# A change to a kernel

A Trainium2 kernel in Tile for eight cores. Each change is traced through the code before it is run; then its result is given, and at the end why.

## The inputs

From the reference program:

~~~python
kernel_name = 'mk_hybrid_d1_jaxref_r8_93badb'
~~~

The reference program's inputs, by name, type and shape, before any split over the cores:

~~~text
L0_attn_a_x: bfloat16 [4, 1024, 128]
L0_attn_a_Wqkv: bfloat16 [384, 128]
L0_attn_a_bqkv: bfloat16 [384]
L0_attn_a_Wo: bfloat16 [128, 128]
L0_attn_a_bo: bfloat16 [128]
L0_attn_b_W_in: bfloat16 [2, 512, 128]
L0_attn_b_conv_w: bfloat16 [2, 256, 4]
L0_attn_b_conv_b: bfloat16 [2, 256]
L0_attn_b_W_x: bfloat16 [2, 40, 256]
L0_attn_b_W_dt: bfloat16 [2, 256, 8]
L0_attn_b_b_dt: bfloat16 [2, 256]
L0_attn_b_A_log: bfloat16 [2, 256, 16]
L0_attn_b_D: bfloat16 [2, 256]
L0_attn_b_W_out: bfloat16 [2, 128, 256]
L0_ffn_gate_weight: bfloat16 [8, 128]
L0_ffn_shared_gate_up: bfloat16 [1876, 128]
L0_ffn_shared_down: bfloat16 [128, 938]
L0_ffn_experts_gate_up: bfloat16 [8, 1876, 128]
L0_ffn_experts_down: bfloat16 [8, 128, 938]
~~~

## The kernel

This version passes the check below. Parts that the changes do not touch are left out, as marked.

~~~python
import contextlib
import numpy as np
import ml_dtypes
import concourse.bass as bass
import concourse.tile as tile
from concourse import mybir
from concourse.libnrt import (
    PhysicalAddress,
    get_dma_mask_from_physical,
    logical_to_physical_core_id,
)
BF = mybir.dt.bfloat16
F32 = mybir.dt.float32
I32 = mybir.dt.int32
AF = mybir.ActivationFunctionType
ALU = mybir.AluOpType
AX = mybir.AxisListType
ET = mybir.EngineType
GROUPS = [list(range(8))]
ALL3 = ("core_a", "core_b", "hbm")
D = 128
I = 938
LAG = 3
CAP = 112
EPS = 1e-5
def input_shard_spec():
    return {
        "L0_attn_a_x": (("core_a", "core_b"), None, None),
        "L0_attn_b_W_dt": (None, "hbm", None),
        "L0_attn_b_b_dt": (None, "hbm"),
        "L0_attn_b_A_log": (None, "hbm", None),
        "L0_attn_b_D": (None, "hbm"),
        "L0_ffn_experts_gate_up": (ALL3, None, None),
        "L0_ffn_experts_down": (ALL3, None, None),
    }
def bc(ap, axis, n):
    a = ap.unsqueeze(axis)
    shape = list(a.shape)
    shape[axis] = n
    return a.to_broadcast(shape)
CB = {}
CF = {}
def _tables():
    b, f = [], []
    def add(dst, lst, name, arr):
        arr = np.asarray(arr, np.float32).reshape(128, -1)
        o = sum(a.shape[1] for a in lst)
        dst[name] = (o, o + arr.shape[1])
        lst.append(arr)
    p = np.arange(128)
    add(CB, b, "ident", np.eye(128))
    add(CB, b, "tri", (p[:, None] < p[None, :]))
    add(CB, b, "ones", np.ones((128, 128)))
    e = np.zeros((128, 248))
    e[p, 120 + p % 8] = 1.0
    add(CB, b, "esel", e)
    add(CB, b, "iota", np.tile(np.arange(CAP) - 256.0, (128, 1)))
    add(CB, b, "grp", (p[:, None] // 8 == np.arange(16)[None, :]))
    add(CB, b, "mod", (p[:, None] % 8 == np.arange(8)[None, :]))
    m = np.full((128, 64), -1e30)
    for r in range(128):
        m[r, r % 32 + 1 : r % 32 + 33] = 0.0
    m0 = m.copy()
    m0[:, :32] = -1e30
    add(CB, b, "mask", m)
    add(CF, f, "identf", np.eye(128))
    add(CF, f, "hm", (p[:, None] // 8 == np.arange(16)[None, :]))
    add(CF, f, "slot", p[:, None] - 256.0)
    tb = np.concatenate(b, 1).astype(ml_dtypes.bfloat16)
    tf = np.concatenate(f, 1).astype(np.float32)
    mk = np.stack([m0, m], 1).astype(ml_dtypes.bfloat16)
    return tb, tf, mk
def kernel(tc, ins, outs):
# ... lines 74 to 82 left out
    with es:
        P1 = es.enter_context(tc.sbuf_pool(name="persist", bufs=1))
        WK = es.enter_context(tc.sbuf_pool(name="work", bufs=2))
        PS = es.enter_context(tc.psum_pool(name="psum", bufs=2))
        def sb(shape, dt, name):
            return P1.tile(shape, dt, name=name)
        def bank(tag, shape, dt=F32, bufs=None):
            n = {"s": 2, "w": 2, "t": 1, "o": 1, "m": 2}[tag]
            return PS.tile(shape, dt, name="ps_" + tag, tag=tag, bufs=n)
# ... lines 92 to 94 left out
        def big():
            return WK.tile([128, 4096], BF, name="big", tag="big", bufs=4)
# ... lines 97 to 102 left out
        def load_ffn(eng, wn, dn, gu, dw):
            eng.dma_start(
                out=wn[0:42, 7:16:8, :], in_=gu.rearrange("(k r) d -> r k d", k=2)[896:I]
            )
            for k in range(2):
                eng.dma_start(
                    out=wn[:, 8 * k : 8 * k + 7, :],
                    in_=gu[I * k : I * k + 896, :].rearrange("(p c) d -> p c d", p=128),
                )
            eng.dma_start(out=dn[:, 0:I], in_=dw)
# ... lines 113 to 115 left out
        def load_x(k):
            nc.sync.dma_start(
                out=xb[k][:], in_=x_in[0, bass.ds(hb * 256 + 512 * k, 256), :].rearrange("(q p) d -> p q d", p=128)
            )
            nc.sync.dma_start(out=xh[k][:, 0, :], in_=x_in[0, bass.ds(hb * 224 if k == 0 else hb * 256 + 480, 32), :])
        xr = [sb([128, 2, D], BF, f"xr{k}") for k in range(2)]
        def load_xr(k):
            nc.sync.dma_start(
                out=xr[k][:], in_=x_in[0, bass.ds(hb * 256 + 512 * k, 256), :].rearrange("(p q) d -> p q d", q=2)
            )
# ... lines 126 to 145 left out
        W = ins["L0_attn_b_W_in"]
# ... lines 147 to 171 left out
        def cb(name):
            return cbt[:, CB[name][0] : CB[name][1]]
        def cf(name):
            return cft[:, CF[name][0] : CF[name][1]]
        ident, tri, ones, esel, iota = cb("ident"), cb("tri"), cb("ones"), cb("esel"), cb("iota")
        identf, hm, slot = cf("identf"), cf("hm"), cf("slot")
        mine = big()[:, 0:3072]
# ... lines 179 to 191 left out
        def transpose_ffn(wn, dn, dst, engs):
            for part in range(3):
                ps = bank("m", [128, 8, 128], BF)
                for c in range(8):
                    src = wn[:, 8 * part + c, :] if part < 2 else dn[:, c:896:7] if c < 7 else dn[:, 896:1024]
                    nc.tensor.transpose(ps[:, c, :], src, ident)
                o = dst[:, 1024 * part : 1024 * part + 1024]
                s = ps[:].rearrange("p c d -> p (c d)")
                if engs[part] == "v":
                    nc.vector.tensor_copy(o, s)
                else:
                    nc.scalar.copy(o, s)
# ... lines 204 to 235 left out
        def gate_weights():
            gateT_ = sb([128, 8], F32, "gateT")
            ps = bank("m", [128, 8, 128], BF)
            nc.tensor.transpose(ps[:, 0, 0:8], gate_n[:], ident[0:8, 0:8])
            nc.vector.tensor_copy(gateT_[:], ps[:, 0, 0:8])
            return gateT_
        def mamba_weights():
# ... lines 243 to 252 left out
            def layer(l):
# ... lines 254 to 270 left out
                for h in range(2):
                    for b in range(2):
                        nc.vector.tensor_copy(wbc[:, h, b], bc(ps[:, 3 + h, 8 + 16 * b : 24 + 16 * b], 2, 8))
                wdtT = sb([8, 128], BF, f"wdtT{l}")
                nc.vector.tensor_copy(wdtT[:], ps[0:8, 5, :])
# ... lines 276 to 289 left out
        def layernorm(x, P, n, o, split=False):
            st = WK.tile([128, 2, 6], F32, name="ln_st", bufs=3)
            mv = WK.tile([128, 2, 2], F32, name="ln_mv", bufs=3)
            rs = WK.tile([128, 2], F32, name="ln_rs", bufs=3)
            for i in range(n):
                nc.vector.bn_stats(st[:P, i, :], x[:P, i, :])
                nc.vector.bn_aggr(mv[:P, i, :], st[:P, i, :])
            marks["ln"] = nc.vector.tensor_scalar_add(rs[:P, 0:n], mv[:P, 0:n, 1], EPS).ins
            pw = nc.gpsimd.tensor_tensor(rs[:P, 0:n], rs[:P, 0:n], nhalf[:P, 0:n], ALU.pow)
            def normalize():
                for i in range(n):
                    nc.vector.tensor_scalar(o[:P, i, :], x[:P, i, :], mv[:P, i, 0:1], rs[:P, i : i + 1], ALU.subtract, ALU.mult)
            if split:
                return normalize
            normalize()
            return pw
        x1 = [sb([128, 2, D], F32, f"x1_{k}") for k in range(2)]
        xn_all = []
        for k in range(2):
            xn = WK.tile([128, 2, D], BF, name="a_xn")
            xnh = WK.tile([128, 1, D], BF, name="a_xnh")
            pw = layernorm(xb[k], 128, 2, xn)
            if k == 0:
                pw0 = layernorm(xh[k], 32, 1, xnh)
                with tc.issue_after(pw0.ins):
                    inc = cc.remote_dma_broadcast_einops(wall[:], mine, remote_sem=cc.sems[0], repeat="R p f -> S p R f")
                cc.wait_inc(cc.sems[0], inc, acquire=[wall[:]])
            else:
                pw = layernorm(xh[k], 32, 1, xnh)
            xn_all.append((xn, xnh))
        sel = sb([128, 16, 128], BF, "sel")
        vws = [
            WK.tile([128, 4, 512], BF, name="b_hs", bufs=3)[:].rearrange("p a t -> p (a t)")[:, 0:1152].rearrange(
                "p (s g a d) -> p s g a d", s=8, g=8, a=2
            )
            for _ in range(2)
        ]
        with tc.issue_after(pw.ins):
            for vw in vws:
                nc.gpsimd.memset(vw, 0.0)
                nc.gpsimd.memset(vw[0:64, :, :, 0, 8:9], 1.0)
                nc.gpsimd.memset(vw[64:128, :, :, 1, 8:9], 1.0)
            for g in range(16):
                nc.gpsimd.tensor_copy(sel[:, g, :].rearrange("p (n j) -> p n j", n=16), bc(ident[:, 8 * g : 8 * g + 8], 1, 16))
        def scale_taps(l):
            o = WK.tile([128, 4, 512], BF, name="b_hs", bufs=3)[:, 0:2, :].rearrange("p h (k d) -> p h k d", k=4)
            for h in range(2):
                nc.gpsimd.tensor_tensor(o[:, h], bc(win[:, l, h, :], 1, 4), bc(cwb[:, l, h, :], 2, 128), ALU.mult)
            return o.rearrange("p h k d -> p (h k) d")
        scaled0 = scale_taps(0)
        al = sb([128, 2, 16, 8], BF, "al")
        for l in range(2):
            nc.gpsimd.tensor_tensor(al[:, l], bc(alog[:, l, :], 2, 8), bc(cb("mod"), 1, 16), ALU.mult)
        anchors = []
        def attention(k):
            xn, xnh = xn_all[k]
            xnT = WK.tile([128, 288], BF, name="a_xnT")
            tp = bank("w", [128, 8, 128], BF)
            for q in range(2):
                nc.tensor.transpose(tp[:, q, :], xn[:, q, :], ident)
            nc.tensor.transpose(tp[:, 2, 0:32], xnh[0:32, 0, :], ident[0:32, 0:32])
            nc.vector.tensor_copy(xnT[:, 32:288], tp[:, 0:2, :].rearrange("p q d -> p (q d)"))
            nc.vector.tensor_copy(xnT[:, 0:32], tp[:, 2, 0:32])
            qps = bank("m", [128, 512])
            nc.tensor.matmul(qps[:, 0:256], lhsT=wqkvT[:, 0, :], rhs=xnT[:, 32:288], start=True, stop=True)
            qT = WK.tile([128, 256], BF, name="a_qT")
            nc.scalar.activation(qT[:], qps[:, 0:256], AF.Identity, bias=bqs[:], scale=8.0 ** -0.5)
            kps = bank("m", [128, 512])
            nc.tensor.matmul(kps[:, 0:288], lhsT=wqkvT[:, 1, :], rhs=xnT[:], start=True, stop=True)
            kT = WK.tile([128, 288], BF, name="a_kT")
            nc.scalar.activation(kT[:], kps[:, 0:288], AF.Identity, bias=bqkv[:, 1:2])
            yield
            qm = big()[:].rearrange("p (c s h i) -> p c s h i", c=4, s=8, h=4)
            for h in range(16):
                qp, h4, a = h // 8, (h // 2) % 4, h % 2
                qd = qm[:, 2 * qp + a, :, h4, :]
                qs = qT[:].rearrange("p (s i) -> p s i", s=8)
                if h4 == 3 or (h4 == 2 and qp):
                    nc.scalar.activation(qd, qs, AF.Copy, scale=hm[:, h : h + 1])
                else:
                    nc.vector.tensor_scalar_mul(qd, qs, hm[:, h : h + 1])
            for s4 in range(2):
                vps = bank("m", [128, 4, 128])
                for s in range(4):
                    s0 = 32 * (4 * s4 + s)
                    for a in range(2):
                        nc.tensor.matmul(
                            vps[64 * a : 64 * a + 64, s, :], lhsT=xnT[:, s0 : s0 + 64], rhs=wqkvT[:, 2, :], start=True, stop=True
                        )
                v5 = vps[:].rearrange("p s (g a d) -> p s g a d", g=8, a=2)
                o = vws[k][:, 4 * s4 : 4 * s4 + 4]
                cp = nc.vector.tensor_copy if s4 else nc.scalar.copy
                for a in range(2):
                    cp(o[64 * a : 64 * a + 64, :, :, a, 0:8], v5[64 * a : 64 * a + 64, :, :, a, :])
            yield
            for t in range(2):
                yps = bank("o", [128, 8, 2, 9])
                for b in range(2):
                    sp = 2 * t + b
                    S = bank("s", [128, 2, 4, 64])
                    if k == 0 and sp == 0:
                        nc.tensor.matmul(S[:, 0], lhsT=ident, rhs=bc(mask2[:, 0, :], 1, 4), start=True, stop=False, skip_group_check=True)
                        nc.tensor.matmul(
                            S[:, 1], lhsT=ident, rhs=bc(cb("mask"), 1, 4), start=False, stop=False, skip_group_check=True
                        )
                    else:
                        nc.tensor.matmul(
                            S[:].rearrange("p s q k -> p (s q) k"), lhsT=ident, rhs=bc(cb("mask"), 1, 8), start=True, stop=False, skip_group_check=True
                        )
                    for s in range(2):
                        sg = 2 * sp + s
                        for qd in range(4):
                            nc.tensor.matmul(
                                S[:, s, qd, :],
                                lhsT=qm[:, qd, sg, :, :].rearrange("p h i -> p (h i)"),
                                rhs=kT[:, 32 * sg : 32 * sg + 64],
                                start=False,
                                stop=(s == 1 and qd == 3),
                                skip_group_check=True,
                            )
                    nmx = WK.tile([128, 8], BF, name="a_mx", bufs=3)
                    Sv = S[:].rearrange("p s q k -> p (s q) k")
                    nc.vector.tensor_reduce(nmx[:], Sv, AX.X, ALU.max, negate=True)
                    nc.tensor.matmul(Sv, lhsT=ident, rhs=bc(nmx[:], 2, 64), start=False, stop=True, skip_group_check=True)
                    pb = WK.tile([128, 512], BF, name="c1")[:].rearrange("p (a b) -> p a b", a=4)
                    nc.scalar.activation(pb.rearrange("p a b -> p (a b)"), S[:].rearrange("p s q k -> p (s q k)"), AF.Exp)
                    tp = bank("w", [128, 8, 128], BF)
                    for j in range(4):
                        nc.tensor.transpose(tp[:, j, :], pb[:, j, :], ident)
                    pT = WK.tile([128, 512], BF, name="c2")[:].rearrange("p (a b) -> p a b", a=4)
                    ex = nc.scalar.copy(pT, tp[:, 0:4, :])
                    for s in range(2):
                        sg = 2 * sp + s
                        pr = 32 * (sg % 4)
                        for qp in range(2):
                            for h4 in range(4):
                                nc.tensor.matmul(
                                    yps[pr : pr + 32, 4 * qp + h4, :, :],
                                    lhsT=pT[:, 2 * s + qp, 32 * h4 : 32 * h4 + 32],
                                    rhs=vws[k][:, sg, 4 * qp + h4, :, :],
                                    start=True,
                                    stop=True,
                                )
                    yield
                rc = WK.tile([128, 16], F32, name="a_rc")
                y9 = yps[:].rearrange("p g a e -> p (g a) e")
                nc.vector.reciprocal(rc[:], y9[:, :, 8])
                yn = WK.tile([128, 16, 8], BF, name="a_yn")
                nc.vector.tensor_tensor(yn[:], y9[:, :, 0:8], bc(rc[:], 2, 8), ALU.mult)
                tp = bank("w", [128, 8, 128], BF)
                nc.tensor.transpose(tp[:, 0, :], yn[:].rearrange("p h d -> p (h d)"), ident)
                yT = WK.tile([128, 128], BF, name="a_yT")
                nc.vector.tensor_scalar_add(yT[:], tp[:, 0, :], bqkv[:, 2:3])
                ops = bank("m", [128, 2, 128])
                rows = slice(64 * t, 64 * t + 64)
                yq = yT[:].rearrange("c (p q) -> c q p", q=2)
                for q in range(2):
                    nc.tensor.matmul(ops[rows, q, :], lhsT=yq[:, q, :], rhs=wqkvT[:, 3, :], start=True, stop=False)
                    mm = nc.tensor.matmul(ops[rows, q, :], lhsT=ones[0:1, 0:64], rhs=bo_row[:], start=False, stop=True)
                last = nc.vector.tensor_add(x1[k][rows, :, :], ops[rows, :, :], xr[k][rows, :, :])
                anchors[0:] = [last.ins, mm.ins, ex.ins]
                yield
        less = sb([128, 1], F32, "less")
        nc.gpsimd.memset(less[:], -1.0)
        idle = sb([128, 1], BF, "idle")
        def moe(xin, xout, both, k, table=True, lag=2, deep=False, late=False):
            xn = WK.tile([128, 2, D], F32, name="m_xn", bufs=1)
            normalize = layernorm(xin, 128, 2, xn, split=True)
            yield
            normalize()
            yield
            tpf = bank("t", [128, 2, 128])
            for q in range(2):
                nc.tensor.transpose(tpf[:, q, :], xn[:, q, :], identf)
            yield
            xTf = WK.tile([128, 256], F32, name="m_xTf", bufs=1)
            nc.vector.tensor_copy(xTf[:], tpf[:].rearrange("p q d -> p (q d)"))
            xT = both["xT"][:, k, :]
            nc.scalar.copy(xT, tpf[:].rearrange("p q d -> p (q d)"))
            xnb = WK.tile([128, 2, D], BF, name="m_xnb", bufs=1)
            nc.scalar.copy(xnb[:], xn[:])
            yield
            lg = bank("t", [128, 2, 8])
            for q in range(2):
                nc.tensor.matmul(lg[:, q, :], lhsT=xTf[:, 128 * q : 128 * q + 128], rhs=gateT[:], start=True, stop=True)
            yield
            t8 = WK.tile([128, 2, 8], F32, name="m_t8")
            for q in range(2):
                nc.vector.max(t8[:, q, :], lg[:, q, :])
            mk = WK.tile([128, 2, 8], BF, name="m_mk")
            nc.vector.tensor_tensor(mk[:], lg[:], bc(t8[:, :, 1], 2, 8), ALU.is_ge)
            ex = WK.tile([128, 2, 8], F32, name="m_ex")
            nc.vector.tensor_tensor(ex[:], lg[:], bc(t8[:, :, 0], 2, 8), ALU.subtract)
            if table:
                nc.scalar.activation(ex[:], ex[:], AF.Exp)
                nc.scalar.activation(idle[:], ex[:, 0, 0:1], AF.Silu)
            else:
                v = WK.tile([128, 2, 8], F32, name="m_v")
                nc.scalar.activation(v[:], ex[:], AF.Silu, bias=less[:])
                nc.vector.scalar_tensor_tensor(ex[:], ex[:], -1.0, v[:], ALU.add, ALU.subtract)
                nc.vector.reciprocal(ex[:], ex[:])
                nc.vector.tensor_mul(ex[:], ex[:], v[:])
            yield
            pos = bank("t", [128, 3, 8])
            nc.tensor.matmul(pos[:, 0, :], lhsT=tri, rhs=mk[:, 0, :], start=True, stop=True)
            nc.tensor.matmul(pos[:, 1, :], lhsT=ones, rhs=mk[:, 0, :], start=True, stop=False)
            nc.tensor.matmul(pos[:, 1, :], lhsT=tri, rhs=mk[:, 1, :], start=False, stop=True)
            nc.tensor.matmul(pos[0:1, 2, :], lhsT=ones[:, 0:1], rhs=mk[:, 0, :], start=True, stop=False)
            nc.tensor.matmul(pos[0:1, 2, :], lhsT=ones[:, 0:1], rhs=mk[:, 1, :], start=False, stop=True)
            yield
            pm = both["pm"][:, 2 * k : 2 * k + 2, :]
            nc.vector.scalar_tensor_tensor(pm, pos[:, 0:2, :], -256.0, mk[:], ALU.add, ALU.mult)
            nc.vector.tensor_reduce(both["count"][:, k : k + 1], pos[0:1, 2, :], AX.X, ALU.max)
            cw = both["cw"][:, 2 * k : 2 * k + 2, :]
            def weights():
                zs = WK.tile([128, 2], F32, name="m_zs")
                nc.vector.tensor_reduce(zs[:], ex[:], AX.X, ALU.add)
                exm = WK.tile([128, 2, 8], F32, name="m_exm")
                nc.vector.tensor_mul(exm[:], ex[:], mk[:])
                den = WK.tile([128, 2], F32, name="m_den")
                nc.vector.tensor_reduce(den[:], exm[:], AX.X, ALU.add)
                nc.vector.scalar_tensor_tensor(den[:], zs[:], 1e-8, den[:], ALU.mult, ALU.add)
                nc.vector.reciprocal(den[:], den[:])
                nc.vector.tensor_tensor(cw, exm[:], bc(den[:], 2, 8), ALU.mult)
            if not late:
                weights()
            yield
            pT = bank("t", [8, 256])
            for q in range(2):
                nc.tensor.transpose(pT[:, 128 * q : 128 * q + 128], pm[:, q, :], identf)
            yield
            pTs = WK.tile([8, 256], BF, name="m_pT")
            nc.scalar.copy(pTs[:], pT[:])
            pd = tc.dram_tile([8, 256], BF, name="dram_pos")
            nc.sync.dma_start(out=pd, in_=pTs[:])
            pbc = WK.tile([128, 8, 256], BF, name="m_pbc", bufs=2)
            nc.sync.dma_start(out=pbc[0:CAP], in_=bc(pd, 0, CAP))
            G = WK.tile([128, 2, 8, CAP], BF, name="m_G", bufs=1)
            for e in range(8):
                for q in range(2):
                    nc.vector.tensor_scalar(G[:, q, e, :], iota, pm[:, q, e : e + 1], None, ALU.is_equal)
            if late:
                weights()
            yield
            xg = WK.tile([128, 8, CAP], BF, name="m_xg", bufs=2)
            for e4 in range(2):
                gp = bank("t", [128, 4, CAP])
                for j in range(4):
                    for q in range(2):
                        nc.tensor.matmul(
                            gp[:, j, :], lhsT=xnb[:, q, :], rhs=G[:, q, 4 * e4 + j, :], start=(q == 0), stop=(q == 1)
                        )
                nc.scalar.copy(xg[:, 4 * e4 : 4 * e4 + 4, :], gp[:])
                yield
            cp = bank("t", [128, 8])
            cs = WK.tile([128, 8], F32, name="m_cs")
            S = pbc
            def extras(i):
                if i == 3:
                    for e in range(8):
                        for q in range(2):
                            nc.tensor.matmul(
                                cp[0:CAP, e : e + 1], lhsT=G[:, q, e, :], rhs=cw[:, q, e : e + 1], start=(q == 0), stop=(q == 1)
                            )
                if i == 5:
                    nc.vector.tensor_copy(cs[0:CAP], cp[0:CAP])
                if i == 11:
                    nc.vector.tensor_scalar(S[0:CAP], pbc[0:CAP], slot[0:CAP], None, ALU.is_equal)
            ys = WK.tile([128, 8, 128], BF, name="m_ys", bufs=2)
            yps = {}
            def down(e, c4, h):
                Wt = wall[:, e, :]
                if e % 4 == 0 and c4 == 0:
                    yps[0] = bank("o", [128, 4, 128])
                yp = yps[0]
                for j in range(4):
                    c = 4 * c4 + j
                    nc.tensor.matmul(
                        yp[0:CAP, e % 4, :],
                        lhsT=h[:, j, :],
                        rhs=Wt[:, 2048 + 128 * c : 2176 + 128 * c],
                        start=(e % 4 == 0 and c == 0),
                        stop=(e % 4 == 3 and c == 7),
                        skip_group_check=True,
                    )
                if e % 4 == 3 and c4 == 1:
                    nc.vector.tensor_tensor(
                        ys[0:CAP, e - 3 : e + 1, :], yp[0:CAP], bc(cs[0:CAP, e - 3 : e + 1], 2, 128), ALU.mult
                    )
            queue = []
            def later(f, *a):
                queue.append((f, a))
                if len(queue) > lag:
                    f, a = queue.pop(0)
                    f(*a)
            for e in range(8):
                Wt = wall[:, e, :]
                for c4 in range(2):
                    third = deep and (2 * e + c4) % 3 == 2
                    g = bank("m" if third else "s", [128, 4, CAP])
                    u = bank("m" if third else "w", [128, 4, CAP])
                    for j in range(4):
                        c = 4 * c4 + j
                        nc.tensor.matmul(g[:, j, :], lhsT=Wt[:, 128 * c : 128 * c + 128], rhs=xg[:, e, :], start=True, stop=True)
                    for j in range(4):
                        c = 4 * c4 + j
                        nc.tensor.matmul(
                            u[:, j, :], lhsT=Wt[:, 1024 + 128 * c : 1152 + 128 * c], rhs=xg[:, e, :], start=True, stop=True
                        )
                    sg = WK.tile([128, 4, CAP], BF, name="m_sg", bufs=2)
                    nc.scalar.activation(sg[:], g[:], AF.Silu)
                    h = WK.tile([128, 4, CAP], BF, name="m_h", bufs=2)
                    nc.vector.tensor_mul(h[:], u[:], sg[:])
                    later(down, e, c4, h)
                    extras(2 * e + c4)
                    yield
            def down_shared(c2, h):
                if c2 == 0:
                    yps[1] = bank("o", [128, 2, 128])
                op = yps[1]
                for j in range(2):
                    c = 2 * c2 + j
                    for q in range(2):
                        nc.tensor.matmul(
                            op[:, q, :],
                            lhsT=h[:, j, 128 * q : 128 * q + 128],
                            rhs=wsh[:, 2048 + 128 * c : 2176 + 128 * c],
                            start=(c == 0 and q == 0),
                            stop=False,
                            skip_group_check=True,
                        )
            for c2 in range(4):
                g = bank("s", [128, 2, 256])
                u = bank("w", [128, 2, 256])
                for j in range(2):
                    c = 2 * c2 + j
                    nc.tensor.matmul(g[:, j, :], lhsT=wsh[:, 128 * c : 128 * c + 128], rhs=xT, start=True, stop=True)
                for j in range(2):
                    c = 2 * c2 + j
                    nc.tensor.matmul(u[:, j, :], lhsT=wsh[:, 1024 + 128 * c : 1152 + 128 * c], rhs=xT, start=True, stop=True)
                sg = WK.tile([128, 512], BF, name="c1")[:].rearrange("p (a b) -> p a b", a=2)
                nc.scalar.activation(sg, g[:], AF.Silu)
                h = WK.tile([128, 512], BF, name="c2")[:].rearrange("p (a b) -> p a b", a=2)
                nc.vector.tensor_mul(h, u[:], sg)
                later(down_shared, c2, h)
                yield
            while queue:
                f, a = queue.pop(0)
                f(*a)
            op = yps[1]
            for e in range(8):
                for q in range(2):
                    nc.tensor.matmul(
                        op[:, q, :],
                        lhsT=S[0:CAP, e, 128 * q : 128 * q + 128],
                        rhs=ys[0:CAP, e, :],
                        start=False,
                        stop=(e == 7 and q == 1),
                        skip_group_check=True,
                    )
            nc.vector.tensor_add(xout, op[:], xin[:])
            yield
        def together():
            return dict(
                xT=WK.tile([128, 2, 256], BF, name="m_xT", bufs=1),
                pm=WK.tile([128, 4, 8], F32, name="m_pm", bufs=1),
                cw=WK.tile([128, 4, 8], BF, name="m_cw", bufs=1),
                count=WK.tile([1, 2], F32, name="m_cnt", bufs=1),
            )
        def overflow_flag(both):
            over = WK.tile([1, 2], I32, name="m_over")
            c = both["count"]
            nc.vector.tensor_max(c[:, 0:1], c[:, 0:1], c[:, 1:2])
            nc.vector.tensor_scalar(over[:], c[:, 0:1].to_broadcast([1, 2]), float(CAP), None, ALU.is_gt)
            both["over"] = over
        def overflow_share(both):
            ov = both["ov"] = WK.tile([128, 4, 8], BF, name="m_ov", bufs=1)
            nc.vector.scalar_tensor_tensor(ov[:], both["pm"][:], CAP - 256.0, both["cw"][:], ALU.is_ge, ALU.mult)
        def overflow(both, xs):
            n = nc.values_load(both["over"][0:1, 0:1], engines=[ET.PE, ET.Activation, ET.Pool], min_val=0, max_val=1)
            acc = WK.tile([128, 512], F32, name="b_u", bufs=1)
            xT = both["xT"][:].rearrange("p k t -> p (k t)")
            for half in range(2):
                with tc.If(n > 0):
                    for e in range(4 * half, 4 * half + 4):
                        Wt = wall[:, e, :]
                        dg = WK.tile([128, 4, 128], BF, name="b_dt", bufs=2)
                        nc.gpsimd.tensor_tensor(dg[:], bc(ident, 1, 4), bc(both["ov"][:, :, e], 2, 128), ALU.mult)
                        op = bank("m", [128, 512])
                        nc.tensor.matmul(op[:], lhsT=ones, rhs=dg[:].rearrange("p a b -> p (a b)"), start=True, stop=True)
                        share = WK.tile([128, 512], BF, name="b_dtu", bufs=2)
                        nc.scalar.copy(share[:], op[:])
                        yp = bank("m", [128, 512])
                        for c in range(8):
                            g, u = bank("s", [128, 512]), bank("w", [128, 512])
                            nc.tensor.matmul(g[:], lhsT=Wt[:, 128 * c : 128 * c + 128], rhs=xT, start=True, stop=True)
                            nc.tensor.matmul(u[:], lhsT=Wt[:, 1024 + 128 * c : 1152 + 128 * c], rhs=xT, start=True, stop=True)
                            sg = WK.tile([128, 512], BF, name="b_ch", bufs=4)
                            nc.scalar.activation(sg[:], g[:], AF.Silu)
                            h = WK.tile([128, 512], BF, name="b_ch", bufs=4)
                            nc.scalar.copy(h[:], u[:])
                            nc.gpsimd.tensor_mul(h[:], h[:], sg[:])
                            nc.tensor.matmul(
                                yp[:], lhsT=Wt[:, 2048 + 128 * c : 2176 + 128 * c], rhs=h[:], start=(c == 0), stop=(c == 7)
                            )
                        if e == 0:
                            nc.scalar.copy(acc[:], yp[:])
                            nc.gpsimd.tensor_mul(acc[:], acc[:], share[:])
                        else:
                            y = WK.tile([128, 512], F32, name="b_BC")
                            nc.scalar.copy(y[:], yp[:])
                            nc.gpsimd.tensor_mul(y[:], y[:], share[:])
                            nc.gpsimd.tensor_add(acc[:], acc[:], y[:])
                    if half == 1:
                        tp = bank("m", [128, 4, 128])
                        for q in range(4):
                            nc.tensor.transpose(tp[:, q, :], acc[:, 128 * q : 128 * q + 128], identf)
                        y = WK.tile([128, 512], F32, name="b_BC")
                        nc.scalar.copy(y[:], tp[:].rearrange("p q d -> p (q d)"))
                        yv = y[:].rearrange("p (k q d) -> p k q d", k=2, q=2)
                        for k in range(2):
                            nc.gpsimd.tensor_add(xs[k][:], xs[k][:], yv[:, k])
                yield
        x2 = [sb([128, 2, D], F32, f"x2_{k}") for k in range(2)]
        lnx = [sb([128, 2, D], F32, f"lnx{k}") for k in range(2)]
        x3 = x1
        SEM = {("h", 0): 1, ("h", 1): 2, ("y", 0): 3, ("y", 1): 4, ("o", 0): 5, ("o", 1): 6, ("f", 0): 7, ("f", 1): 8}
        def norm_send(k):
            normalize = layernorm(x2[k], 128, 2, lnx[k], split=True)
            yield
            normalize()
            yield
            tpf = bank("t", [128, 2, 128])
            for q in range(2):
                nc.tensor.transpose(tpf[:, q, :], lnx[k][:, q, :], identf)
            yield
            hs = WK.tile([128, 256], BF, name="n_hs")
            nc.scalar.copy(hs[:].rearrange("c (p q) -> c q p", q=2), tpf[:])
            o = 3 + 512 * k
            def plan(r):
                dst = hp0[:, o + 256 * (r % 2) : o + 256 * (r % 2) + 256]
                return [(r - r % 2 + j, hs[:], dst) for j in range(2)]
            nc.gpsimd.tensor_add(lnx[k][:], lnx[k][:], x2[k][:])
            send(SEM["h", k], 16, 8, plan)
            cc.wait_inc(cc.sems[SEM["h", k]], 16, expected_ns=2000, acquire=[hp0[:, o : o + 512]])
            yield
        hsl = {}
        live = {}
        def prep(l, k, tags="mmmmmm"):
            w = mw[l]
            vec = w["vec"]
            hp = hp0 if l == 0 else hp1
            t0 = 512 * k
            tag = iter(tags)
            u = WK.tile([128, 2, 512], BF, name="b_u", bufs=1)
            z = WK.tile([128, 512], BF, name="b_z")
            for h in range(2):
                ups = bank(next(tag), [128, 512])
                for j in range(4):
                    nc.tensor.matmul(
                        ups[:], lhsT=w["winT"][:, 4 * h + j, :], rhs=hp[:, t0 + j : t0 + j + 512], start=(j == 0), stop=(j == 3)
                    )
                nc.scalar.activation(u[:, h, :], ups[:], AF.Silu, bias=vec[:, h : h + 1])
            yield
# ... lines 754 to 759 left out
            dt = WK.tile([128, 512], BF, name="b_dt", bufs=2)
            nc.scalar.activation(dt[:], dps[:], AF.Softplus, bias=vec[:, 2:3])
            dtu = WK.tile([128, 512], BF, name="b_dtu", bufs=2)
            BC = WK.tile([128, 2, 512], BF, name="b_BC")
# ... lines 764 to 777 left out
        def spread(l, k):
            v = live[l, k]
            for g in range(16):
                if g % 4 == 0:
                    x_ = v["x", g // 4] = big()[:].rearrange("p (w g t) -> p w g t", w=2, g=4)
                    nc.sync.dma_start(
                        out=x_[:, 1].rearrange("p g t -> p (g t)"),
                        in_=bc(v["dr"][:, g : g + 4, :].rearrange("j g t -> j (g t)"), 0, 16),
                    )
                dps = bank("s", [128, 512])
# ... lines 788 to 790 left out
        def times_b(l, k, i):
            v = live[l, k]
            x_ = v["x", i][:, 1]
            nc.vector.tensor_tensor(x_, x_, bc(v["BC"][:, 0, :], 1, 4), ALU.mult)
        def scan(l, k):
            v = live[l, k]
            BC = v["BC"]
            yps = v["y"] = bank("m", [128, 512])
            nc.tensor.matmul(yps[:], lhsT=mw[l]["dd"][:], rhs=v["u"][:, 0, :], start=True, stop=False)
            late = []
            def collect(g, ch):
                nc.tensor.matmul(yps[:], lhsT=esel[:, 120 - 8 * g : 248 - 8 * g], rhs=ch[:], start=False, stop=(g == 15))
            times_b(l, k, 0)
            for g in range(16):
                if g % 4 == 0:
                    hs = WK.tile([128, 4, 512], BF, name="b_hs", bufs=3)
                x_ = v["x", g // 4]
                a, b, h = x_[:, 0, g % 4, :], x_[:, 1, g % 4, :], hs[:, g % 4, :]
                if g % 4 == 2 and g < 12:
                    times_b(l, k, g // 4 + 1)
                init = 0.0 if k == 0 else carry[l][:, g : g + 1]
                nc.vector.tensor_tensor_scan(h, a, b, init, ALU.mult, ALU.add)
                if k == 0 and g % 4 == 3:
                    nc.gpsimd.tensor_copy(carry[l][:, g - 3 : g + 1], hs[:, :, 511])
                ch = WK.tile([128, 512], BF, name="b_ch", bufs=4)
                (nc.vector if g > 13 and (l, k) == (1, 1) else nc.gpsimd).tensor_mul(ch[:], h, BC[:, 1, :])
                late.append((g, ch))
                if g >= LAG:
                    collect(*late.pop(0))
                yield
            while len(late) > 1:
                collect(*late.pop(0))
            yield
            collect(*late.pop(0))
        def finish(l, k):
            v = live[l, k]
            y = WK.tile([128, 512], BF, name="b_yt", bufs=2)
            nc.vector.tensor_mul(y[:], v["y"][:], v["z"][:])
            if l == 0:
                def plan(r):
                    return [(r - r % 2 + j, y[:], yg[k][:, r % 2, :]) for j in range(2)]
                send(SEM["y", k], 16, 8, plan)
                cc.wait_inc(cc.sems[SEM["y", k]], 16, expected_ns=2000, acquire=[yg[k][:]])
            else:
                def plan(r):
                    return [(r - r % 2 + j, y[:, 256 * j : 256 * j + 256], yo[k][:, r % 2, :]) for j in range(2)]
                send(SEM["o", k], 16, 8, plan)
                cc.wait_inc(cc.sems[SEM["o", k]], 16, expected_ns=2000, acquire=[yo[k][:]])
        def post(l, k, tag="m"):
            if l == 0:
                ps = bank(tag, [128, 512])
                for r in range(2):
                    nc.tensor.matmul(ps[:], lhsT=mw[0]["woutT"][:, r, :], rhs=yg[k][:, r, :], start=(r == 0), stop=(r == 1))
                yield
                nc.scalar.copy(hp1[:, 3 + 512 * k : 515 + 512 * k], ps[:])
            else:
                ps = bank(tag, [128, 2, 128])
                yq = yo[k][:].rearrange("c r (p q) -> c r q p", q=2)
                for q in range(2):
                    for r in range(2):
                        nc.tensor.matmul(
                            ps[:, q, :], lhsT=yq[:, r, q, :], rhs=mw[1]["woutT"][:, r, :],
                            start=(r == 0), stop=(r == 1),
                        )
                yield
                nc.vector.tensor_add(x3[k][:], ps[:], lnx[k][:])
        def output(k):
            plan = lambda r: [(0, fin[k][:].rearrange("p q d -> p (q d)"), every[k][:, r, :])]
            send(SEM["f", k], 32, 4, plan)
            for arm in tc.SwitchCoreId([ET.Pool], n=128):
                if arm.logical % 8 == 0:
                    cc.wait_inc(cc.sems[SEM["f", k]], 32, acquire=[every[k][:]])
            ov = out[:, 512 * k : 512 * k + 512, :].rearrange("b (h p q) d -> p b h (q d)", h=2, q=2)
            ev = every[k][:].rearrange("p (b h) c -> p b h c", h=2)
            for b in range(4):
                (nc.sync if b % 2 or k == 0 else nc.scalar).dma_start(out=ov[:, b], in_=ev[:, b])
        fin = [sb([128, 2, D], BF, f"fin{k}") for k in range(2)]
        def step(gen, n):
            for _ in range(n):
                if next(gen, gen) is gen:
                    return False
            return True
        def run(*gens):
            gens = list(gens)
            while gens:
                gens = [g for g in gens if step(g, 1)]
        a0, a1 = attention(0), attention(1)
        step(a0, 3)
        gateT = gate_weights()
        step(a1, 2)
        run(a0)
        both = together()
        m0 = moe(x1[0], x2[0][:], both, 0, lag=0)
        m1 = moe(x1[1], x2[1][:], both, 1, table=False)
        step(m0, 2)
        with contextlib.ExitStack() as after:
            for ins_ in anchors:
                after.enter_context(tc.issue_after(ins_))
            layer = mamba_weights()
        run(a1)
        step(m0, 10)
        step(m1, 8)
        overflow_flag(both)
        overflow_share(both)
        ovf = overflow(both, x1)
        step(m0, 6)
        step(m1, 2)
        step(m0, 4)
        step(ovf, 1)
        step(m1, 2)
        with contextlib.ExitStack() as after:
            for ins_ in anchors:
                after.enter_context(tc.issue_after(ins_))
            mw = [layer(0)]
        step(m0, 2)
        transpose_ffn(wn_s, dn_s, wsh, "svs")
        mw.append(layer(1))
        step(m0, 6)
        step(ovf, 1)
        run(m0)
        es.enter_context(tc.manual_schedule(engines={ET.Activation, ET.PE, ET.DVE}))
        def weave(*plan):
            for i in range(0, len(plan), 2):
                step(plan[i], plan[i + 1])
        n0 = norm_send(0)
        p = prep(0, 0, "mmmmtt")
        weave(n0, 1, m1, 1, n0, 1, m1, 2, n0, 1, m1, 1, n0, 1, m1, 4, p, 1, m1, 1, p, 2, m1, 11)
        n1 = norm_send(1)
        sp = spread(0, 0)
        sc = scan(0, 0)
        weave(sp, 2, sc, 1, m1, 1, n1, 1, sp, 2, sc, 1, n1, 1, n1, 1, sp, 2, n1, 1, sp, 2)
        p = prep(0, 1, "wtwotw")
        weave(sp, 4, sc, 2, p, 1, sc, 2, p, 1, sc, 4, p, 1, sp, 2, sc, 1, sp, 2)
        sp = spread(0, 1)
        for _ in range(7):
            weave(sp, 1, sc, 1)
        weave(sp, 1)
        run(sc)
        sc = scan(0, 1)
        step(sc, 2)
        finish(0, 0)
        def chain(sp, sc, l, k, nl, nk):
            p = prep(nl, nk, "wwtowt")
            o = post(0, nk, "o")
            weave(sp, 3, sc, 1, sp, 3, o, 1, sc, 1, sp, 2, o, 1, p, 1, sc, 2, p, 1, sc, 5, p, 1)
            sp = spread(nl, nk)
            for _ in range(5):
                weave(sc, 1, sp, 1)
            step(sp, 3)
            run(sc)
            sc = scan(nl, nk)
            step(sc, 2)
            finish(l, k)
            return sp, sc
        sp, sc = chain(sp, sc, 0, 1, 1, 0)
        sp, sc = chain(sp, sc, 1, 0, 1, 1)
        o = post(1, 0)
        weave(sp, 4, sc, 1, sp, 4, sc, 1, o, 1, sc, 1, o, 1)
        both = together()
        m0 = moe(x3[0], fin[0][:], both, 0)
        for _ in range(10):
            weave(m0, 1, sc, 1)
        weave(sc, 1, m0, 4)
        run(sc)
        finish(1, 1)
        step(m0, 6)
        m1 = moe(x3[1], fin[1][:], both, 1, table=False, deep=True, late=True)
        o = post(1, 1, "t")
        weave(o, 1, m0, 1, o, 1, m1, 1, m0, 1, m1, 1, m0, 1, m1, 1, m0, 1, m1, 2, m0, 1, m1, 1, m0, 1, m1, 1, m0, 1)
        ovf = overflow(both, (fin[0], x3[1]))
        weave(m1, 1)
        overflow_flag(both)
        weave(m1, 1, m0, 1, m1, 1)
        overflow_share(both)
        weave(m0, 1, ovf, 1, m1, 1, m0, 1, m0, 1, m1, 1)
        run(m0)
        step(m1, 4)
        step(ovf, 1)
        output(0)
        run(m1)
        output(1)
~~~

## The check

Each version is built for the chip and then run in the instruction-level simulator with its race detector on. The run must end, and the outputs must be finite and agree with the reference within bounds. A version can fail by a data race, a semaphore race, a deadlock, NaN or inf, wrong values, a read of memory that it has not written, or a refusal by the build. The simulator fills memory that was never written with NaN and refuses most reads of bytes that still belong to an earlier tile. Tile gives a tile its slot at its first write; tiles of one tag take their slots in the order in which the code first writes them, while other ready work may be reordered; a deadlock over slots is found when the kernel is built. The race detector takes semaphore waits and drains, with what follows from them, as order. Queue order serves between TensorE's matmuls and transposes, except in the row-tile case below; on another engine it does not order a compute instruction's write after an earlier compute instruction's read, whatever the distance. It also counts as data races, when nothing orders them, two engines on one PSUM bank and 32-partition quadrant, reads included; two matmuls from different row tiles of one tiling mode into one bank and quadrant; and two Pool instructions in which different Q7 cores both read or both write the same 16 partitions, the cores being counted from each operand's start partition. A wait on an engine's compute instruction covers its earlier compute instructions. Most reads of SBUF or PSUM bytes last written under another tensor's name are refused, padding included.

## Change 1, to the kernel above

~~~diff
--- before.py
+++ after.py
@@ -452,7 +452,7 @@
         less = sb([128, 1], F32, "less")
         nc.gpsimd.memset(less[:], -1.0)
         idle = sb([128, 1], BF, "idle")
-        def moe(xin, xout, both, k, table=True, lag=2, deep=False, late=False):
+        def moe(xin, xout, both, k, table=True, lag=2, deep=False, late=False, sums="ooo"):
             xn = WK.tile([128, 2, D], F32, name="m_xn", bufs=1)
             normalize = layernorm(xin, 128, 2, xn, split=True)
             yield
@@ -525,9 +525,10 @@
             pbc = WK.tile([128, 8, 256], BF, name="m_pbc", bufs=2)
             nc.sync.dma_start(out=pbc[0:CAP], in_=bc(pd, 0, CAP))
             G = WK.tile([128, 2, 8, CAP], BF, name="m_G", bufs=1)
-            for e in range(8):
-                for q in range(2):
-                    nc.vector.tensor_scalar(G[:, q, e, :], iota, pm[:, q, e : e + 1], None, ALU.is_equal)
+            places = bc(bc(iota, 1, 4), 1, 2)
+            for e4 in range(2):
+                es_ = slice(4 * e4, 4 * e4 + 4)
+                nc.vector.tensor_tensor(G[:, :, es_, :], places, bc(pm[:, :, es_], 3, CAP), ALU.is_equal)
             if late:
                 weights()
             yield
@@ -560,7 +561,7 @@
             def down(e, c4, h):
                 Wt = wall[:, e, :]
                 if e % 4 == 0 and c4 == 0:
-                    yps[0] = bank("o", [128, 4, 128])
+                    yps[0] = bank(sums[e // 4], [128, 4, 128])
                 yp = yps[0]
                 for j in range(4):
                     c = 4 * c4 + j
@@ -605,7 +606,7 @@
                     yield
             def down_shared(c2, h):
                 if c2 == 0:
-                    yps[1] = bank("o", [128, 2, 128])
+                    yps[1] = bank(sums[2], [128, 2, 128])
                 op = yps[1]
                 for j in range(2):
                     c = 2 * c2 + j
@@ -947,14 +948,14 @@
         o = post(1, 0)
         weave(sp, 4, sc, 1, sp, 4, sc, 1, o, 1, sc, 1, o, 1)
         both = together()
-        m0 = moe(x3[0], fin[0][:], both, 0)
+        m0 = moe(x3[0], fin[0][:], both, 0, sums="omo")
         for _ in range(10):
             weave(m0, 1, sc, 1)
         weave(sc, 1, m0, 4)
         run(sc)
         finish(1, 1)
         step(m0, 6)
-        m1 = moe(x3[1], fin[1][:], both, 1, table=False, deep=True, late=True)
+        m1 = moe(x3[1], fin[1][:], both, 1, table=False, late=True, sums="mom")
         o = post(1, 1, "t")
         weave(o, 1, m0, 1, o, 1, m1, 1, m0, 1, m1, 1, m0, 1, m1, 1, m0, 1, m1, 2, m0, 1, m1, 1, m0, 1, m1, 1, m0, 1)
         ovf = overflow(both, (fin[0], x3[1]))
~~~

### Trace

1. The hunks in order.
 - `moe` gains `sums="ooo"`, three PSUM tag letters.
 - `G` (tag `m_G`, one slot) is built by two `nc.vector.tensor_tensor` calls over [128, 2, 4, 112] in place of sixteen `tensor_scalar` calls.
 - `down` takes its accumulator under `sums[e // 4]`.
 - `down_shared` takes its accumulator under `sums[2]`.
 - The last-layer calls become `sums="omo"` for m0 and `sums="mom"` without `deep=True` for m1. Tags `o` (one bank) and `m` (two banks) are touched. No semaphore changes.

2. Shapes of the new `G` build. `iota` is [128, 112]; `bc(iota, 1, 4)` gives [128, 4, 112] and the outer `bc(..., 1, 2)` gives [128, 2, 4, 112], with zero steps on the two middle dims. `pm` is `both["pm"][:, 2*k : 2*k+2, :]`, [128, 2, 8]; `pm[:, :, es_]` is [128, 2, 4], and axis 3 stretched to CAP gives [128, 2, 4, 112]. The output `G[:, :, es_, :]` has steps 896, 112, 1 and the same shape. Trip e4=0 covers experts 0..3 and e4=1 covers 4..7, so all 2*8*112 elements are written.

3. Is a two-input instruction with three free dims legal? The output cannot fold q into e, since 896 is not 4*112. The Trainium skill's page on DVE scalar operands gives the two-tensor layout as three 3-D patterns, and its SBUF page says the partition count is carried separately from the step/count pairs. Three free dims therefore fit. Both inputs are in SBUF and start at partition 0, so the different-quadrant hang is not in play. A bf16 input with an fp32 one is already used in `nc.vector.tensor_mul(exm[:], ex[:], mk[:])`.

4. Values. `iota` holds -256..-145, exact in bf16. `pm` holds (pos - 256) * mk, integers in fp32, and 0 where the expert is not chosen. Zero matches no entry of `iota`, and neither does a position of 112 or more (-144 and up). The comparison gives the same 1.0/0.0 as the scalar form, with G[:, q, e, j] = (j - 256 == pm[:, q, e]).

5. Who writes those bytes first? `pm` comes from the `scalar_tensor_tensor` two stages earlier, and `iota` is a slice of the constant table already used here. Tile tracks both reads. `G`'s slot passes from m0 to m1 after m0's last read, the `cp` matmuls at `i == 3`. In the first layer m0 stands at step 18 (i = 5) before m1 reaches step 10. In the last layer m0 is at 28 then. This closes without a cycle.

6. Stage numbers for the accumulators. Stages 1..12 precede the expert loop, stage 13+i is iteration i, 29..32 are the shared columns, and 33 drains. With lag 2, `down` number j runs at iteration j+2. So `sums[0]` is first written at stage 15 and read out by the `ys` multiply at 22, `sums[1]` lives 23..30, and `sums[2]` lives 31..33.

7. Last layer, m0 ("omo"). It runs to 10, then 14; then `run(sc)` and `finish(1, 1)` consume the scan's `m` bank, and `post(1, 0)` consumed its own earlier. `step(m0, 6)` reaches 20, so `o` is held from 15. The long weave takes m0 to 27 and m1 to 7: m0 frees `o` at 22 and takes one `m` at 23. `post(1, 1, "t")` uses `t` only. The next weaves give m1 8, 9, m0 28, m1 10, m0 29, then `ovf, 1`.

8. Question: does the overflow block, with PE, ACT and DVE in fixed order, starve on `m`? At that point m0's `sums[1]` bank is open until stage 30, which comes after the block, so only one `m` bank is free. Inside the block `op = bank("m", ...)` is written, and `nc.scalar.copy(share[:], op[:])` is its last reader. `yp` is first written only later, after g, u, Silu, copy and the Pool multiply for c=0. A slot is taken at first write, so `yp` can take the bank that `op` gave up. For the next expert, `op` waits on ACT's copy of `yp`, which stands earlier in ACT's order. One bank suffices for e=0, a middle expert and e=3, as slots come from a free pool. Nothing in the block reads or waits for m0's open sum.

9. The second half. Before it come m1 11, m0 30 and 31, m1 12, `run(m0)` to the end, then `step(m1, 4)` to 16. m0's `m` was freed at 30 and its shared `o` (31..33) is done. m1's `sums[0]` has held one `m` since 15. The block again needs one `m` at a time. Its closing `tp = bank("m", [128, 4, 128])` is written after the last `yp` was copied by ACT, so it too has a bank.

10. The rest of m1 ("mom"). `m` is freed at 22, `o` is taken at 23 with m0 finished, and `m` is taken at 31. With `deep` off, g and u rotate over two `s` and two `w` banks, each freed by the Silu and by the multiply, as for m0. There is no shortage.

11. Does an accumulator lose sums by sharing a bank? Every tile owns a whole bank: [128, 4, 128] fp32 is 2048 bytes. The only `start` is on the first matmul (e%4 == 0, c == 0, or c == 0 and q == 0), and the other columns find their bits cleared and overwrite. The Trainium skill's PSUM page states that clear as bank times quadrants written; M=112 rounds up to all four quadrants. The reads stay within 0:CAP or within fully written columns, so nothing stale is read.

12. Engine conflicts on a bank. The open `m` sum and the overflow tiles lie in different banks. Each reuse follows a tracked release, and the `ys` multiply reads after the group's last matmul. The first layer keeps `ooo`, so its bank use is unchanged.

13. Left out: `spread`, `prep` and `send` in part. Their visible banks are finished before the last layer's sums open, and the verdict does not rest on their unseen lines.

14. Weighing. No fault was found. The riskiest new access is `yp` in the overflow block with one `m` bank held across it; the `share` copy of `op` before `yp`'s first write closes it. Second is the three-free-dim compare, which fits the layout. The forecast is that the version passes.

Verdict before the run: it passes the check (chance of passing: 83 in 100).

### Result

The version deadlocked.

~~~text
concourse.bass_interp.DeadlockException: Deadlock detected!
Tile ps_m_4608 (needed by I-4605, BassTileConditionalBlock from kernel.py::674) is waiting for a slot of tag 'm' of pool 'psum' (bufs=2); only 1 of that tag's slots is held (by ps_m_4425), but this control-flow block can't start until as many are free as its body uses.
If the tiles on a line above must be live at the same time, raise bufs= for their tag or give some of them another tag.
Core 0, ins I-4970, InstMatmult from kernel.py::540 deadlocked waiting for instruction I-4605, BassTileConditionalBlock from kernel.py::674 to start in instruction I-4970
Core 0, ins I-4971, InstMatmult from kernel.py::540 deadlocked waiting for instruction I-4970, InstMatmult from kernel.py::540 to start in instruction I-4971
Core 0, ins I-4972, InstMatmult from kernel.py::540 deadlocked waiting for instruction I-4971, InstMatmult from kernel.py::540 to start in instruction I-4972
Core 0, ins I-4975, InstMatmult from kernel.py::540 deadlocked waiting for instruction I-4971, InstMatmult from /op
~~~

## Trying a fix

The block I-4605 needs ps_m_4608 and cannot start until as many `m` slots are free as its body uses. Its body has `op` and `yp` under `m`, so both; ps_m_4425 holds one. The matmuls of line 540 (I-4970 on), m1's gather, stand behind the block. The last line is cut. With `sums="omo"`, m0 takes `m` for its second sum at stage 23 and frees it at 30, but the first `ovf` step follows stage 29: the freeing work is queued behind the block. Step 8 wrongly took `yp`'s reuse of `op`'s bank as enough for the block to start. `sums="mom"` repeats the slip: m1's first sum spans stages 15 to 22, the second block follows 16. A repair can keep sums that cross a block off `m`. Exchanging the two strings does so and keeps the alternation; more `m` banks would exceed PSUM's eight.

~~~diff
--- before.py
+++ after.py
@@ -949,5 +949,5 @@
         weave(sp, 4, sc, 1, sp, 4, sc, 1, o, 1, sc, 1, o, 1)
         both = together()
-        m0 = moe(x3[0], fin[0][:], both, 0, sums="omo")
+        m0 = moe(x3[0], fin[0][:], both, 0, sums="mom")
         for _ in range(10):
             weave(m0, 1, sc, 1)
@@ -956,5 +956,5 @@
         finish(1, 1)
         step(m0, 6)
-        m1 = moe(x3[1], fin[1][:], both, 1, table=False, late=True, sums="mom")
+        m1 = moe(x3[1], fin[1][:], both, 1, table=False, late=True, sums="omo")
         o = post(1, 1, "t")
         weave(o, 1, m0, 1, o, 1, m1, 1, m0, 1, m1, 1, m0, 1, m1, 1, m0, 1, m1, 2, m0, 1, m1, 1, m0, 1, m1, 1, m0, 1)
~~~

m0 holds `m` over stages 15 to 22 and 31 to its end, outside both blocks; its `o` sum, 23 to 30, crosses the first. m1 holds `o` across the second block and takes `m` at 23. m0 frees `o` at 30, before m1's stage 15, and the scan's `m` bank is read by `finish(1, 1)` first. Bank counts stay unchanged. The remaining risk is the new compare for `G`, not yet simulated, or a hidden order fault; both look small. Chance of passing: 88 in 100.

The patched version passed the check.

The run confirms that the exchanged letters build and pass, the new `G` compare included; the patched version was not run on a chip, and neither line was tested alone. The patch cures the fault and keeps the alternation between `o` and `m`. It gives up one freedom: `m1`'s first sum now waits for the bank of `m0`'s second. The printed code shows no further place to mend.

## Why change 1 failed

The rule that decides the case comes from the message: a control-flow block starts only when as many slots of a tag are free as its body uses for the tiles first written in it. Before the change, `bank("o", ...)` kept the long sums off `m` in both layers. The `m` pair that `deep=True` gave `m1` at stage 15 was consumed by that stage's own Silu and multiply, before the second block.

On a chip. The build stops while the instructions are being ordered, so no program exists and nothing reaches a chip.

The trace in hindsight. Step 8 asked the right question and had the right count, "so only one `m` bank is free". It then took the handover of slots inside an `If`, one first write at a time, as enough for the block to start, as if it were straight-line code. A conditional block is scheduled as one unit, not interleaved with outside work, and that should have raised the need for all its slots on entry.

Its last sentence, that nothing in the block "waits for m0's open sum", is false for the same reason. Step 9 repeats the error with "one `m` at a time" while `m1`'s first sum is open, and step 14 closes the riskiest access with the same argument. The stage counts in steps 6 and 7 hold, and the new `G` build was no part of the failure: the patched version keeps it and passes.

To carry over. When a change moves a long-lived accumulator to another tag, count, for each `tc.If` issued while it is open, the slots of that tag that the whole body uses. Either that many must be free beside the accumulator, or its release must be able to run before the block. Where engines keep a manual order, that means that the release is issued before the block.
